# Start-up of the first batch: ScalarE-assisted split of the transposed input, LoRA rows broadcast through TensorE, and an FFN schedule for batch 0 that begins two pairs earlier

A Trainium2 kernel in raw Bass, reviewed for correctness before it was run.

## The reference

~~~python
import numpy as np
import jax
import jax.numpy as jnp
def _softmax(x, axis=-1):
    return jax.nn.softmax(x, axis=axis)
def _gelu(x):
    return jax.nn.gelu(x, approximate=True)
def _silu(x):
    return jax.nn.silu(x)
def _sigmoid(x):
    return jax.nn.sigmoid(x)
def _layernorm(x, axis=-1, eps=1e-05):
    m = jnp.mean(x, axis=axis, keepdims=True)
    v = jnp.var(x, axis=axis, keepdims=True)
    return (x - m) / jnp.sqrt(v + eps)
def _scatter_add(tgt, idx, src, axis=0):
    return tgt.at[idx].add(src)
def _segment_sum(src, seg, n):
    return jax.ops.segment_sum(src, seg, n)
kernel_name = 'mk_prb_d1_jaxref_r4_e9b5a7'
def setup_inputs(seed: int=0):
    np.random.seed(seed)
    _w = jnp.asarray
    def _L0_attn_setup():
        import jax, jax.numpy as jnp
        import numpy as np
        D_MODEL = 256
        N_HEAD = 16
        SEQ = 512
        BATCH = 2
        key = jax.random.key(seed)
        x = jax.random.normal(key, (BATCH, SEQ, D_MODEL), dtype=jnp.float32)
        return {'x': x}
    _L0_attn_in = _L0_attn_setup()
    def _L0_ffn_setup():
        import jax, jax.numpy as jnp
        import numpy as np
        LORA_DIM = 16
        LORA_TOKEN_INDEX = 1
        B, S, D, H = (4, 512, 256, 1024)
        key = jax.random.key(seed)
        ks = jax.random.split(key, 6)
        x = jax.random.normal(ks[0], (B, S, D), dtype=jnp.float32)
        W1 = jax.random.normal(ks[1], (H, D), dtype=jnp.float32) * 0.02
        b1 = jnp.zeros((H,), dtype=jnp.float32)
        W2 = jax.random.normal(ks[2], (D, H), dtype=jnp.float32) * 0.02
        b2 = jnp.zeros((D,), dtype=jnp.float32)
        scale = jnp.asarray(0.001, dtype=jnp.float32)
        return {'x': x, 'W1': W1, 'b1': b1, 'W2': W2, 'b2': b2, 'scale': scale}
    _L0_ffn_in = _L0_ffn_setup()
    _d = {'L0_attn_x': _L0_attn_in['x'], 'L0_ffn_W1': _L0_ffn_in['W1'], 'L0_ffn_b1': _L0_ffn_in['b1'], 'L0_ffn_W2': _L0_ffn_in['W2'], 'L0_ffn_b2': _L0_ffn_in['b2'], 'L0_ffn_scale': _L0_ffn_in['scale']}
    _x0 = _d['L0_attn_x']
    _d['L0_attn_x'] = jax.random.normal(jax.random.fold_in(jax.random.key(seed), 1), (8, 1024, 256), dtype=_x0.dtype)
    del _x0
    return _d
def reference(L0_attn_x, L0_ffn_W1, L0_ffn_b1, L0_ffn_W2, L0_ffn_b2, L0_ffn_scale):
    def _L0_attn_ref(x):
        import jax, jax.numpy as jnp
        import numpy as np
        D_MODEL = 256
        N_HEAD = 16
        SEQ = 512
        BATCH = 2
        B, S, D = x.shape
        H = N_HEAD
        hd = D // H
        qkv = x.reshape(B, S, H, hd).transpose(0, 2, 1, 3)
        q = k = v = qkv
        w = jnp.einsum('bhqd,bhkd->bhqk', q, k) / jnp.sqrt(jnp.asarray(hd, x.dtype))
        causal = jnp.tril(jnp.ones((S, S), dtype=bool))
        mask_value = jnp.finfo(w.dtype).min
        w = jnp.where(causal[None, None, :, :], w, mask_value)
        w = jax.nn.softmax(w, axis=-1)
        out = jnp.einsum('bhqk,bhkd->bhqd', w, v)
        return out.transpose(0, 2, 1, 3).reshape(B, S, D)
    def _L0_ffn_ref(x, W1, b1, W2, b2, scale):
        import jax, jax.numpy as jnp
        import numpy as np
        LORA_DIM = 16
        LORA_TOKEN_INDEX = 1
        B, S, D, H = (4, 512, 256, 1024)
        Bx, Sx, Dx = x.shape
        Hx = W1.shape[0]
        lt = jax.lax.dynamic_slice_in_dim(x, LORA_TOKEN_INDEX, LORA_DIM, axis=1)
        even = lt[:, ::2, :]
        odd = lt[:, 1::2, :]
        m1 = (even[:, :4, :, None] * odd[:, :4, None, :]).reshape(Bx, Hx, Dx)
        m2 = (even[:, 4:, :, None] * odd[:, 4:, None, :]).reshape(Bx, Dx, Hx)
        h = jnp.einsum('bsd,hd->bsh', x, W1) + scale * jnp.einsum('bsd,bhd->bsh', x, m1) + b1
        h = jax.nn.gelu(h, approximate=False)
        out = jnp.einsum('bsh,oh->bso', h, W2) + scale * jnp.einsum('bsh,boh->bso', h, m2) + b2
        return out
    x = L0_attn_x
    xn = _layernorm(x, axis=-1)
    x = x + _L0_attn_ref(xn) + _L0_ffn_ref(xn, L0_ffn_W1, L0_ffn_b1, L0_ffn_W2, L0_ffn_b2, L0_ffn_scale)
    return x
_drawn_inputs = setup_inputs
def setup_inputs(seed=0):
    import zlib
    import numpy as np
    out = dict(_drawn_inputs(seed))
    spreads = {'L0_ffn_b1': (0.0, 0.313), 'L0_ffn_b2': (0.0, 0.1)}
    factors = {}
    for name, (base, spread) in spreads.items():
        noise = np.random.default_rng([zlib.crc32(name.encode()), seed]).standard_normal(out[name].shape)
        drawn = base * np.exp(spread * noise) if base else spread * noise
        out[name] = jnp.asarray(drawn.astype(out[name].dtype))
    for name, factor in factors.items():
        out[name] = (out[name] * factor).astype(out[name].dtype)
    return out
~~~

## The kernel before

This version passed the check below.

~~~python
from contextlib import ExitStack
import concourse.bass as bass
from concourse import mybir
FP32 = mybir.dt.float32
FP32R = mybir.dt.float32r
FP16 = mybir.dt.float16
I32 = mybir.dt.int32
ALU = mybir.AluOpType
ACT = mybir.ActivationFunctionType
B, S, D, HID = 8, 1024, 256, 1024
P = 128
HEADS, HD = 16, 16
NT = S // P
DT = D // P
MT = HID // P
BANK = 512
GH = 4
GROUPS = HEADS // GH
VW = 32
QSCALE = 1024.0
EXP_SCALE = HD ** -0.5 / QSCALE ** 2
EPS = 1e-5
CHUNK = 512
TB = CHUNK // P
NLORA = 4
HEAD_ROWS = 4 * HD
SLOTS = [
    [(0, 0, 512)],
    [(1, 128, 384), (3, 384, 128)],
    [(0, 512, 512)],
    [(2, 256, 256), (6, 768, 256)],
    [(1, 512, 512)],
    [(4, 512, 512)],
    [(2, 512, 512)],
    [(5, 640, 384), (7, 896, 128)],
    [(3, 512, 512)],
]
NS = len(SLOTS)
HALF_DONE = (3, NS - 1)
SEQ = NS * GROUPS
ALL = B * SEQ
RING = 3
assert all(sum(n for _, _, n in segs) == BANK for segs in SLOTS)
assert sum(n for segs in SLOTS for _, _, n in segs) == sum(S - P * kb for kb in range(NT))
def columns(i):
    at = 0
    for kb, q0, n in SLOTS[i]:
        yield kb, q0, n, at, q0 == kb * P
        at += n
DIAG = [sum(c[4] for c in columns(i)) for i in range(NS)]
def masks_before(slot):
    return 2 * (slot // NS * sum(DIAG) + sum(DIAG[:slot % NS]))
PAIRS = SEQ // 2
BETWEEN = {
    2: [("ffn2", 0, 0, 0, 6)],
    11: [("ffn2", 1, 0, 0, 6)],
}
BEHIND = {
    0: [("ffn1", 0, 0, 1)],
    1: [("ffn1", 0, 1, MT)],
    2: [("ffn2", 0, 0, 6, 12)],
    3: [("ffn2", 0, 0, 12, 18)],
    4: [("ffn2", 0, 0, 18, 24)],
    5: [("ffn2", 0, 1, 0, 6)],
    6: [("ffn2", 0, 1, 6, 11), ("xn", 0)],
    7: [("ffn2", 0, 1, 11, 16), ("xn", 1)],
    8: [("ffn2", 0, 1, 16, 20), ("xn", 2)],
    9: [("ffn2", 0, 1, 20, 24), ("xn", 3)],
    10: [("ffn1", 1, 0, MT)],
    11: [("ffn2", 1, 0, 6, 12)],
    12: [("ffn2", 1, 0, 12, 18)],
    13: [("ffn2", 1, 0, 18, 24)],
    14: [("ffn2", 1, 1, 0, 6)],
    15: [("ffn2", 1, 1, 6, 12)],
    16: [("ffn2", 1, 1, 12, 18)],
    17: [("ffn2", 1, 1, 18, 24)],
}
FIRST_BETWEEN = {**BETWEEN, 2: [], 3: [("ffn2", 0, 0, 0, 6)]}
FIRST_BEHIND = {
    **BEHIND,
    0: [],
    1: [],
    2: [("ffn1", 0, 0, MT)],
    3: [("ffn2", 0, 0, 6, 12)],
    4: [("ffn2", 0, 0, 12, 18)],
    5: [("ffn2", 0, 0, 18, 24)],
    6: [("ffn2", 0, 1, 0, 6), ("xn", 0)],
    7: [("ffn2", 0, 1, 6, 12), ("xn", 1)],
    8: [("ffn2", 0, 1, 12, 18), ("xn", 2)],
    9: [("ffn2", 0, 1, 18, 24), ("xn", 3)],
}
def bursts(b):
    return (1, 10) if b else (2, 10)
FFN2_PASSES = 3 * MT
LN_STATS, LN_RSTD, LN_APPLY, ADD_B2 = 2, 3, (3, 4), (5, 7)
SCALE_ODD, ADD_M1, SPLIT_XT, SPLIT_M1, ADD_M2, COPY_V, SPLIT_M2 = 10, 10, 11, 13, 15, 16, (17, 0)
PIECES = 4
XT_USES = 4
EARLY = (4, 2)
GELUS = 4
def early_before(b, c):
    return sum(EARLY) * b + sum(EARLY[:c])
def work_of(table, b, p):
    for what, *arg in table.get(p, ()):
        if what != "xn" or b + 1 < B:
            yield what, b + (what == "xn"), *arg
def between(b, p):
    return work_of(BETWEEN if b else FIRST_BETWEEN, b, p)
def behind(b, p):
    return work_of(BEHIND if b else FIRST_BEHIND, b, p)
def heads_of(g):
    return slice(2 * GH * (g // 2) + g % 2, 2 * GH * (g // 2 + 1), 2)
def _uses():
    pieces = [("xn", 0, u) for u in range(XT_USES)]
    for b in range(B):
        for p in range(PAIRS):
            for what, of, *key in (*between(b, p), *behind(b, p)):
                if what == "ffn1":
                    pieces += [(what, of, key[0], m) for m in range(*key[1:])]
                elif what == "xn" or key[3] == FFN2_PASSES:
                    pieces.append((what, of, *key[:2]))
    bank, had, end = {}, [0, 0], {}
    for piece in pieces:
        what, b, *key = piece
        at = sum(key) % 2 if what == "ffn1" else key[1] if what == "ffn2" else key[0] % 2 if b == 0 else 0
        bank[piece] = at, had[at]
        had[at] += 1
        end[piece] = len(end)
    return {piece: (*bank[piece], end[piece]) for piece in bank}
USE = _uses()
assert len(USE) == XT_USES * B + B * (2 * MT + 2 * DT)
STACK_DMAS = 2 + GH
STORE_DMAS = 3
QUARTERS = P // VW
OUT_DMAS = QUARTERS * DT * 2
def attention_ffn(nc, x, w1t, w2t, b1, b2, scale, out):
    ctx = ExitStack()
    with ctx:
        def sb(name, shape, dt=FP32):
            return ctx.enter_context(nc.sbuf_tensor(name, shape, dt))
        def pb(name, shape):
            return ctx.enter_context(nc.psum_tensor(name, shape, FP32))
        def sem(name):
            return ctx.enter_context(nc.semaphore(name))
        k_dram = nc.dram_tensor("k_dram", [B, HEADS, HD, 2, S], FP16, kind="Internal").ap()
        q_dram = nc.dram_tensor("q_dram", [B, HEADS, HD, 2, 2, S], FP16, kind="Internal").ap()
        even_dram = nc.dram_tensor("even_dram", [B, 2 * NLORA, D], FP32, kind="Internal").ap()
        q_stack = sb("q_stack", [P, 2, 2, S], FP16)
        k_stack = sb("k_stack", [P, 2, 2, S], FP16)
        probs = sb("probs", [P, RING, GH, BANK])
        v_ones = sb("v_ones", [P, NT, HEADS, VW])
        xn = sb("xn", [P, NT, D])
        xt_w2 = sb("xt_w2", [P, DT * S])
        xt = xt_w2[:, :].rearrange("p (t s) -> p t s", t=DT)
        w2 = xt_w2[:, :].rearrange("p (t o) -> p t o", t=MT)
        w1 = sb("w1", [P, DT, HID])
        xt_hi = sb("xt_hi", [P, DT, S], FP32R)
        xt_lo = sb("xt_lo", [P, DT, S], FP32R)
        xt_pair = sb("xt_pair", [P, 2, DT, S], FP16)
        w1_hi = sb("w1_hi", [P, DT, HID], FP32R)
        w1_lo = sb("w1_lo", [P, DT, HID], FP32R)
        w2_hi = sb("w2_hi", [P, MT, D], FP32R)
        w2_lo = sb("w2_lo", [P, MT, D], FP32R)
        gelu = sb("gelu", [P, GELUS, CHUNK])
        g_hi = sb("g_hi", [P, MT, CHUNK], FP32R)
        g_lo = sb("g_lo", [P, MT, CHUNK], FP32R)
        even = sb("even", [P, 2 * NLORA, D])
        odd = sb("odd", [P, DT, 2 * NLORA])
        acc = sb("acc", [P, 2, DT, S // VW, VW])
        o_sb = sb("o_sb", [P, BANK])
        rden = sb("rden", [P, BANK // VW, 1])
        o_norm = sb("o_norm", [P, BANK // VW, HD])
        stats = sb("stats", [P, NT, 6])
        mean_var = sb("mean_var", [P, NT, 2])
        var_eps = sb("var_eps", [P, NT, 1])
        rstd = sb("rstd", [P, NT, 1])
        newton = sb("newton", [P, NT, 1])
        ident = sb("ident", [P, P])
        b1_sb = sb("b1_sb", [P, MT])
        b2_sb = sb("b2_sb", [P, DT, VW])
        scale_sb = sb("scale_sb", [P, 1])
        scores = pb("scores", [P, 2, 2 * BANK])
        o_ps = pb("o_ps", [P, 2, BANK])
        work = pb("work", [P, 2, BANK])
        consts_in, b1_in = sem("consts_in"), sem("b1_in")
        ident_zero, ident_made, v_ones_made = sem("ident_zero"), sem("ident_made"), sem("v_ones_made")
        x_in = [sem(f"x_in{i}") for i in range(4)]
        acc_in, w1_in, w2_in = sem("acc_in"), sem("w1_in"), sem("w2_in")
        stacks_in = [sem("stacks_in0"), sem("stacks_in1")]
        even_out, even_in, out_stored = sem("even_out"), sem("even_in"), sem("out_stored")
        xn_half_ready = sem("xn_half_ready")
        pair_out = [sem(f"pair_out{t}") for t in range(DT)]
        scores_ready, exp_done, masked, pv_done = sem("scores_ready"), sem("exp_done"), sem("masked"), sem("pv_done")
        o_evac = [sem("o_evac0"), sem("o_evac1")]
        work_ready = sem("work_ready")
        work_free = [sem("work_free0"), sem("work_free1")]
        g_split, m2_added, gelu_early = sem("g_split"), sem("m2_added"), sem("gelu_early")
        w1_ready, w2_ready = sem("w1_ready"), sem("w2_ready")
        xn_ready, pair_ready, xt_split, v_ready = sem("xn_ready"), sem("pair_ready"), sem("xt_split"), sem("v_ready")
        o_added, ffn_added, w2_half_free = sem("o_added"), sem("ffn_added"), sem("w2_half_free")
        chain = sem("chain")
        block = ctx.enter_context(nc.Block())
        def x_quarter(eng, b, i):
            blocks = slice(NT // 4 * i, NT // 4 * (i + 1))
            eng.dma_start(xn[:, blocks, :], x[b, :, :].rearrange("(t p) d -> p t d", p=P)[:, blocks, :])\
               .then_inc(x_in[i], 16)
        def acc_quarter(eng, b, j):
            eng.dma_start(acc[VW * j:VW * (j + 1), b % 2, :, :, :],
                          x[b, :, :].rearrange("(a r) (t j c) -> j r t a c", r=VW, t=DT, j=QUARTERS)[j]).then_inc(acc_in, 16)
        def q_part(eng, b, t, part):
            heads = slice(HEADS // DT * t, HEADS // DT * (t + 1))
            eng.dma_start(q_dram[b, heads, :, :, part, :].rearrange("h c a s -> (h c) a s"),
                          xt_pair[:, part, t, :].unsqueeze(1).broadcast_to([P, 2, S])).then_inc(pair_out[t], 16)
        def stacks_half(eng, b, g, h):
            rows = slice(HEAD_ROWS * h, HEAD_ROWS * (h + 1))
            eng.dma_start(q_stack[rows, g % 2, :, :],
                          q_dram[b, heads_of(g), :, :, :, :].rearrange("(u h) c a e s -> h (c a e) u s", h=2)[h])\
               .then_inc(stacks_in[g % 2], 16)
            for u in range(GH // 2):
                eng.dma_start(k_stack[rows, g % 2, u, :],
                              k_dram[b, heads_of(g), :, :, :].rearrange("(u h) c a s -> u h (c a) s", h=2)[u, h]
                              .unsqueeze(1).broadcast_to([2 * HD, 2, S])).then_inc(stacks_in[g % 2], 16)
        @block.sync
        def _(sp):
            def load_x(b):
                for i in range(4):
                    x_quarter(sp, b, i)
            def load_acc(b):
                for j in range(QUARTERS):
                    acc_quarter(sp, b, j)
            def store_acc(b, half, t):
                sp.wait_ge(o_added, 2 * (GROUPS * b + 2 * t + 1) + half + 1)
                sp.wait_ge(ffn_added, 2 * DT * b + DT * half + t + 1)
                rows = slice(BANK // VW * half, BANK // VW * (half + 1))
                for j in range(QUARTERS):
                    sp.dma_start(out[b, :, :].rearrange("(a r) (t j c) -> j r t a c", r=VW, t=DT, j=QUARTERS)[j, :, t, rows, :],
                                 acc[VW * j:VW * (j + 1), b % 2, t, rows, :]).then_inc(out_stored, 16)
            def load_w1():
                sp.dma_start(w1[:, :, :], w1t.rearrange("(t p) h -> p t h", p=P)).then_inc(w1_in, 16)
            def load_w2():
                sp.dma_start(w2, w2t.rearrange("(t p) o -> p t o", p=P)).then_inc(w2_in, 16)
            def store_even(b):
                sp.dma_start(even_dram[b, :, :], xn[1:1 + 4 * NLORA:2, 0, :]).then_inc(even_out, 16)
            def load_even(b):
                sp.wait_ge(even_out, 16 * b + 16)
                sp.dma_start(even[:, :, :], even_dram[b, :, :].partition_broadcast(P)).then_inc(even_in, 16)
            def store_k(b, t):
                heads = slice(HEADS // DT * t, HEADS // DT * (t + 1))
                sp.wait_ge(pair_ready, DT * b + t + 1)
                sp.dma_start(k_dram[b, heads, :, :, :].rearrange("h c a s -> (h c) a s"),
                             xt_pair[:, :, t, :]).then_inc(pair_out[t], 16)
            def store_heads(b, t):
                store_k(b, t)
                for part in range(2):
                    q_part(sp, b, t, part)
            def load_stacks(b, g):
                sp.wait_ge(pair_out[g // 2], 16 * STORE_DMAS * (b + 1))
                for h in range(2):
                    stacks_half(sp, b, g, h)
            def scored(slots):
                sp.wait_ge(scores_ready, 2 * slots)
            x_quarter(sp, 0, 0)
            x_quarter(sp, 0, 2)
            load_w1()
            sp.wait_ge(xn_half_ready, 1)
            store_even(0)
            store_k(0, 0)
            q_part(sp, 0, 0, 0)
            sp.wait_ge(pair_out[0], 16 * STORE_DMAS)
            stacks_half(sp, 0, 0, 0)
            load_even(0)
            store_heads(0, 1)
            load_stacks(0, 1)
            sp.wait_ge(xt_split, 1)
            load_w2()
            for b in range(B):
                more = b + 1 < B
                if more:
                    sp.wait_ge(v_ready, GROUPS * (b + 1))
                    load_x(b + 1)
                    sp.wait_ge(w1_ready, b + 1)
                    load_w1()
                if b:
                    store_acc(b - 1, 1, 1)
                scored(SEQ * b + NS)
                load_stacks(b, 2)
                if more:
                    if b:
                        sp.wait_ge(out_stored, 16 * OUT_DMAS * b)
                    load_acc(b + 1)
                    sp.wait_ge(xn_ready, b + 2)
                    store_even(b + 1)
                    sp.wait_ge(m2_added, b + 1)
                    load_even(b + 1)
                store_acc(b, 0, 0)
                scored(SEQ * b + 2 * NS)
                load_stacks(b, 3)
                if more:
                    store_heads(b + 1, 0)
                    store_heads(b + 1, 1)
                    sp.wait_ge(xt_split, b + 2)
                    load_w2()
                    scored(SEQ * b + 3 * NS)
                    load_stacks(b + 1, 0)
                store_acc(b, 1, 0)
                store_acc(b, 0, 1)
                if more:
                    scored(SEQ * (b + 1))
                    load_stacks(b + 1, 1)
            store_acc(B - 1, 1, 1)
            sp.wait_ge(out_stored, 16 * OUT_DMAS * B)
        @block.gpsimd
        def _(pool):
            pool.memset(ident[:, :], 0.0).then_inc(ident_zero, 1)
            pool.memset(v_ones[:, :, :, HD:HD + 1], 1.0)
            pool.memset(v_ones[:, :, :, HD + 1:VW], 0.0).then_inc(v_ones_made, 1)
            pool.wait_ge(ident_zero, 1)
            pool.affine_select(out=ident[:, :], in_=ident[:, :], compare_op=ALU.not_equal, fill=1.0, base=0,
                               pattern=[[-1, P]], channel_multiplier=1).then_inc(ident_made, 1)
            for slot in range(ALL):
                if not DIAG[slot % NS]:
                    continue
                for half in range(2):
                    pool.wait_ge(exp_done, 2 * slot + half + 1)
                    for _, _, _, at, diagonal in columns(slot % NS):
                        if diagonal:
                            blk = probs[:, slot % RING, 2 * half:2 * half + 2, at:at + P]
                            pool.affine_select(out=blk, in_=blk, compare_op=ALU.is_ge, fill=0.0, base=0,
                                               pattern=[[0, 2], [1, P]], channel_multiplier=-1).then_inc(masked, 1)
        @block.scalar
        def _(act):
            def exps(slot):
                for half in range(2):
                    act.wait_ge(scores_ready, 2 * slot + half + 1)
                    act.activation(probs[:, slot % RING, 2 * half:2 * half + 2, :].rearrange("p h q -> p (h q)"),
                                   scores[:, half, :], ACT.Exp, scale=EXP_SCALE).then_inc(exp_done, 1)
            def copy_v(g):
                act.copy(v_ones[:, :, heads_of(g), 0:HD],
                         xn[:, :, :].rearrange("p t (h d) -> p t h d", h=HEADS)[:, :, heads_of(g), :]).then_inc(v_ready, 1)
            def gelus(b, c):
                for m in range(MT):
                    bank, had, end = USE["ffn1", b, c, m]
                    done = MT * (2 * b + c) + m
                    if m < EARLY[c]:
                        act.wait_ge(work_free[bank], had + 1)
                        act.activation(gelu[:, m % GELUS, :], gelu[:, m % GELUS, :], ACT.Gelu,
                                       bias=b1_sb[:, m:m + 1]).then_inc(gelu_early, 1)
                        continue
                    act.wait_ge(work_ready, end + 1)
                    act.wait_ge(g_split, done + 1 - GELUS)
                    act.activation(gelu[:, m % GELUS, :], work[:, bank, :], ACT.Gelu,
                                   bias=b1_sb[:, m:m + 1]).then_inc(work_free[bank], 1)
            x_quarter(act, 0, 1)
            x_quarter(act, 0, 3)
            act.dma_start(scale_sb[:, :], scale.partition_broadcast(P)).then_inc(consts_in, 16)
            act.dma_start(b1_sb[:, :], b1).then_inc(b1_in, 16)
            for j in range(QUARTERS):
                act.dma_start(b2_sb[VW * j:VW * (j + 1), :, :],
                              b2.rearrange("(t j c) -> j t c", t=DT, j=QUARTERS)[j].partition_broadcast(VW))\
                   .then_inc(consts_in, 16)
                acc_quarter(act, 0, j)
            act.wait_ge(xn_ready, 1)
            act.wait_ge(v_ones_made, 1)
            copy_v(0)
            act.wait_ge(pair_ready, 1)
            q_part(act, 0, 0, 1)
            copy_v(1)
            act.wait_ge(pair_out[0], 16 * STORE_DMAS)
            stacks_half(act, 0, 0, 1)
            copy_v(2)
            copy_v(3)
            exps(0)
            exps(1)
            act.wait_ge(b1_in, 16)
            for b in range(B):
                for p in range(PAIRS):
                    slot = SEQ * b + 2 * p
                    for ahead in (slot + 2, slot + 3):
                        if ahead < ALL:
                            exps(ahead)
                    if p in bursts(b):
                        gelus(b, bursts(b).index(p))
        @block.tensor
        def _(pe):
            def bank_for(*piece):
                bank, had, _ = USE[piece]
                if had:
                    pe.wait_ge(work_free[bank], had)
                return bank
            def scores_of(slot):
                b, g, i = slot // SEQ, slot // NS % GROUPS, slot % NS
                if i == 0:
                    pe.wait_ge(stacks_in[g % 2], 16 * STACK_DMAS * (2 * b + g // 2 + 1))
                for half in range(2):
                    if 2 * slot + half >= 2:
                        pe.wait_ge(exp_done, 2 * slot + half - 1)
                    for kb, q0, n, at, _ in columns(i):
                        for h in range(2):
                            rows = slice(HEAD_ROWS * h, HEAD_ROWS * (h + 1))
                            last = pe.matmul(scores[:, half, h * BANK + at:h * BANK + at + n],
                                             k_stack[rows, g % 2, half, kb * P:(kb + 1) * P],
                                             q_stack[rows, g % 2, half, q0:q0 + n], start=at == 0, stop=True,
                                             skip_group_check=True)
                    last.then_inc(scores_ready, 1)
            def times_v(slot):
                b, g, i = slot // SEQ, slot // NS % GROUPS, slot % NS
                if i == 0:
                    pe.wait_ge(v_ready, GROUPS * b + g + 1)
                pe.wait_ge(exp_done, 2 * slot + 2)
                masks = masks_before(slot) + DIAG[i]
                for kb, q0, n, at, diagonal in columns(i):
                    half = q0 // BANK
                    if diagonal:
                        masks += 1
                        pe.wait_ge(masked, masks)
                    if kb == 0 and slot >= NS:
                        pe.wait_ge(o_evac[half], GROUPS * b + g)
                    for j in range(GH):
                        last = pe.matmul(o_ps[VW * j:VW * (j + 1), half, q0 % BANK:q0 % BANK + n],
                                         v_ones[:, kb, heads_of(g).start + 2 * j, :], probs[:, slot % RING, j, at:at + n],
                                         start=kb == 0, stop=True, skip_group_check=True)
                last.then_inc(pv_done, 1)
            def ffn1(b, c, first, until):
                tok = slice(CHUNK * c, CHUNK * (c + 1))
                if c == 0 and first == 0:
                    pe.wait_ge(w1_ready, b + 1)
                    pe.wait_ge(xt_split, b + 1)
                for m in range(first, until):
                    hid = slice(P * m, P * (m + 1))
                    bank = bank_for("ffn1", b, c, m)
                    passes = [(w, xx, t) for t in range(DT) for w, xx in ((w1_hi, xt_hi), (w1_hi, xt_lo), (w1_lo, xt_hi))]
                    for n, (w, xx, t) in enumerate(passes):
                        last = pe.matmul(work[:, bank, :], w[:, t, hid], xx[:, t, tok],
                                         start=n == 0, stop=n == len(passes) - 1)
                    last.then_inc(work_ready, 1)
            def ffn2(b, c, t, first, until):
                if first == 0 and t == 0:
                    pe.wait_ge(w2_ready, 2 * b + 1)
                bank = bank_for("ffn2", b, c, t) if first == 0 else USE["ffn2", b, c, t][0]
                cols = slice(P * t, P * (t + 1))
                passes = [(gg, w, m) for m in range(MT) for gg, w in ((g_hi, w2_hi), (g_lo, w2_hi), (g_hi, w2_lo))]
                for n in range(first, until):
                    gg, w, m = passes[n]
                    if t == 0 and n % 3 == 0:
                        pe.wait_ge(g_split, MT * (2 * b + c) + m + 1)
                    if t == 0 and n == FFN2_PASSES // 2:
                        pe.wait_ge(w2_ready, 2 * b + 2)
                    last = pe.matmul(work[:, bank, :], w[:, m, cols], gg[:, m, :],
                                     start=n == 0, stop=n == FFN2_PASSES - 1)
                    if (c, t, n) == (1, 1, FFN2_PASSES // 2 - 1):
                        last.then_inc(w2_half_free, 1)
                if until == FFN2_PASSES:
                    last.then_inc(work_ready, 1)
            def transpose_xn(b, u):
                if b == 0 and u == 0:
                    pe.wait_ge(xn_half_ready, 1)
                else:
                    pe.wait_ge(xn_ready, b + 1)
                bank = bank_for("xn", b, u)
                for t in range(BANK // P):
                    last = pe.transpose(work[:, bank, P * t:P * (t + 1)],
                                        xn[:, 4 * (u % 2) + t, P * (u // 2):P * (u // 2 + 1)], ident[:, :])
                last.then_inc(work_ready, 1)
            pe.wait_ge(ident_made, 1)
            for u in range(XT_USES):
                transpose_xn(0, u)
            scores_of(0)
            scores_of(1)
            for b in range(B):
                for p in range(PAIRS):
                    slot = SEQ * b + 2 * p
                    if slot + 2 < ALL:
                        scores_of(slot + 2)
                    end = (b, p) == (B - 1, PAIRS - 1)
                    if not end:
                        times_v(slot)
                        times_v(slot + 1)
                    for what, of, *arg in between(b, p):
                        ffn2(of, *arg)
                    if slot + 3 < ALL:
                        scores_of(slot + 3)
                    for what, of, *arg in behind(b, p):
                        if what == "ffn1":
                            ffn1(of, *arg)
                        elif what == "ffn2":
                            ffn2(of, *arg)
                        else:
                            transpose_xn(of, *arg)
                    if end:
                        times_v(slot)
                        times_v(slot + 1)
        @block.vector
        def _(dve):
            links = [0]
            def link(ins):
                links[0] += 1
                ins.then_inc(chain, 1)
                dve.wait_ge(chain, links[0])
            def ln_stats(b):
                for t in range(NT):
                    if t % (NT // 4) == 0:
                        dve.wait_ge(x_in[t // (NT // 4)], 16 * b + 16)
                    ins = dve.bn_stats(stats[:, t, :], xn[:, t, :])
                link(ins)
                for t in range(NT):
                    ins = dve.bn_aggr(mean_var[:, t, :], stats[:, t, :])
                link(ins)
            def ln_rstd():
                link(dve.tensor_scalar(var_eps[:, :, :], mean_var[:, :, 1:2], EPS, None, ALU.add))
                link(dve.tensor_scalar(newton[:, :, :].bitcast(I32), var_eps[:, :, :].bitcast(I32), 1, None,
                                       ALU.logical_shift_right))
                link(dve.tensor_scalar(rstd[:, :, :].bitcast(I32), newton[:, :, :].bitcast(I32), -1.0,
                                       float(0x5F3759DF), ALU.mult, ALU.add))
                for _ in range(3):
                    link(dve.scalar_tensor_tensor(newton[:, :, :], rstd[:, :, :], -0.5, rstd[:, :, :], ALU.mult, ALU.mult))
                    link(dve.tensor_tensor(newton[:, :, :], newton[:, :, :], var_eps[:, :, :], ALU.mult))
                    link(dve.scalar_tensor_tensor(rstd[:, :, :], newton[:, :, :], 1.5, rstd[:, :, :], ALU.add, ALU.mult))
            def ln_apply(half, done):
                for t in range(NT // 2 * half, NT // 2 * (half + 1)):
                    ins = dve.tensor_scalar(xn[:, t, :], xn[:, t, :], mean_var[:, t, 0:1], rstd[:, t, :],
                                            ALU.subtract, ALU.mult)
                if done is not None:
                    ins.then_inc(done, 1)
            def evac_xt(b, u):
                bank, _, end = USE["xn", b, u]
                dve.wait_ge(work_ready, end + 1)
                dve.tensor_copy(xt[:, u // 2, BANK * (u % 2):BANK * (u % 2 + 1)], work[:, bank, :])\
                   .then_inc(work_free[bank], 1)
            def evacuated(*piece):
                bank, had, _ = USE[piece]
                dve.wait_ge(work_free[bank], had + 1)
            def split_pair(b, t):
                evacuated("xn", b, 2 * t)
                evacuated("xn", b, 2 * t + 1)
                dve.wait_ge(pair_out[t], 16 * STORE_DMAS * b)
                link(dve.tensor_scalar(xt_pair[:, 0, t, :], xt[:, t, :], QSCALE, None, ALU.mult))
                dve.scalar_tensor_tensor(xt_pair[:, 1, t, :], xt[:, t, :], QSCALE, xt_pair[:, 0, t, :],
                                         ALU.mult, ALU.subtract).then_inc(pair_ready, 1)
            def split(hi, lo, full, done):
                link(dve.tensor_copy(hi, full))
                dve.tensor_tensor(lo, full, hi.bitcast(FP32), ALU.subtract).then_inc(done, 1)
            def scale_odd():
                rows = xt[:, :, 2:2 + 4 * NLORA:2]
                link(dve.tensor_scalar(odd[:, :, :], rows, scale_sb[:, 0:1], None, ALU.mult))
            def split_pieces(hi, lo, full, done, count=PIECES):
                n = hi.shape[1] // count
                pieces = [slice(n * i, n * (i + 1)) for i in range(count)]
                for cols in pieces:
                    ins = dve.tensor_copy(hi[:, cols], full[:, cols])
                link(ins)
                for cols in pieces:
                    ins = dve.tensor_tensor(lo[:, cols], full[:, cols], hi[:, cols].bitcast(FP32), ALU.subtract)
                ins.then_inc(done, 1)
            def split_xt():
                split_pieces(xt_hi[:, :, :].rearrange("p t s -> p (t s)"), xt_lo[:, :, :].rearrange("p t s -> p (t s)"),
                             xt_w2[:, :], xt_split)
            def copy_v(g):
                dve.tensor_copy(v_ones[:, :, heads_of(g), 0:HD],
                                xn[:, :, :].rearrange("p t (h d) -> p t h d", h=HEADS)[:, :, heads_of(g), :])\
                   .then_inc(v_ready, 1)
            def add_m1(b):
                dve.wait_ge(w1_in, 16 * b + 16)
                dve.wait_ge(even_in, 16 * b + 16)
                for t in range(DT):
                    for i in range(NLORA):
                        part = w1[:, t, D * i:D * (i + 1)]
                        ins = dve.scalar_tensor_tensor(part, even[:, i, :], odd[:, t, i:i + 1], part, ALU.mult, ALU.add)
                link(ins)
            def split_m1():
                split_pieces(w1_hi[:, :, :].rearrange("p t h -> p (t h)"), w1_lo[:, :, :].rearrange("p t h -> p (t h)"),
                             w1[:, :, :].rearrange("p t h -> p (t h)"), w1_ready)
            def add_m2(b):
                dve.wait_ge(w2_in, 16 * b + 16)
                step = HID // D
                cols = D // NLORA
                w2_v = w2.rearrange("p (c t) o -> p c t o", t=DT)
                for t in range(DT):
                    for i in range(NLORA):
                        part = w2_v[:, :, t, cols * i:cols * (i + 1)]
                        ins = dve.scalar_tensor_tensor(
                            part, even[:, NLORA + i, :].rearrange("p (a c) -> p c a", c=step),
                            odd[:, t, NLORA + i:NLORA + i + 1], part, ALU.mult, ALU.add)
                ins.then_inc(m2_added, 1)
                dve.wait_ge(m2_added, b + 1)
            def split_m2(half):
                rows = slice(MT // 2 * half, MT // 2 * (half + 1))
                split_pieces(w2_hi[:, rows, :].rearrange("p t o -> p (t o)"), w2_lo[:, rows, :].rearrange("p t o -> p (t o)"),
                             w2[:, rows, :].rearrange("p t o -> p (t o)"), w2_ready, PIECES // 2)
            def add_b2(b, t):
                dve.wait_ge(acc_in, 16 * QUARTERS * (b + 1))
                part = acc[:, b % 2, t, :, :]
                link(dve.tensor_tensor(part, part, b2_sb[:, t, :].unsqueeze(1).broadcast_to([P, S // VW, VW]), ALU.add))
            def evac_o(slot):
                b, g, half = slot // SEQ, slot // NS % GROUPS, HALF_DONE.index(slot % NS)
                dve.wait_ge(pv_done, slot + 1)
                dve.transpose(o_sb[:, :], o_ps[:, half, :]).then_inc(o_evac[half], 1)
                dve.wait_ge(o_evac[half], slot // NS + 1)
                o_t = o_sb[:, :].rearrange("p (a c) -> p a c", c=VW)
                link(dve.reciprocal(rden[:, :, :], o_t[:, :, HD:HD + 1]))
                link(dve.tensor_tensor(o_norm[:, :, :], o_t[:, :, 0:HD],
                                       rden[:, :, :].broadcast_to([P, BANK // VW, HD]), ALU.mult))
                part = acc[:, b % 2, g // 2, BANK // VW * half:BANK // VW * (half + 1), HD * (g % 2):HD * (g % 2 + 1)]
                dve.tensor_tensor(part, part, o_norm[:, :, :], ALU.add).then_inc(o_added, 1)
                dve.wait_ge(o_added, 2 * (slot // NS) + half + 1)
            def add_ffn(b, c, t):
                bank, _, end = USE["ffn2", b, c, t]
                dve.wait_ge(work_ready, end + 1)
                dve.transpose(o_sb[:, :], work[:, bank, :]).then_inc(work_free[bank], 1)
                evacuated("ffn2", b, c, t)
                part = acc[:, b % 2, t, CHUNK // VW * c:CHUNK // VW * (c + 1), :]
                dve.tensor_tensor(part, part, o_sb[:, :].rearrange("p (a c) -> p a c", c=VW), ALU.add)\
                   .then_inc(ffn_added, 1)
                dve.wait_ge(ffn_added, 2 * DT * b + DT * c + t + 1)
            def copy_early(b, c, first, until):
                for m in range(first, min(until, EARLY[c])):
                    bank, _, end = USE["ffn1", b, c, m]
                    dve.wait_ge(work_ready, end + 1)
                    dve.tensor_copy(gelu[:, m % GELUS, :], work[:, bank, :]).then_inc(work_free[bank], 1)
            def split_gelu(b, c):
                for m in range(MT):
                    if m < EARLY[c]:
                        dve.wait_ge(gelu_early, early_before(b, c) + m + 1)
                    else:
                        evacuated("ffn1", b, c, m)
                    split(g_hi[:, m, :], g_lo[:, m, :], gelu[:, m % GELUS, :], g_split)
            dve.wait_ge(v_ones_made, 1)
            ln_stats(0)
            ln_rstd()
            ln_apply(0, xn_half_ready)
            ln_apply(1, xn_ready)
            for t in range(DT):
                for half in range(2):
                    dve.wait_ge(work_ready, 2 * t + half + 1)
                    tok = slice(BANK * half, BANK * (half + 1))
                    link(dve.tensor_scalar(xt_pair[:, 0, t, tok], work[:, half, :], QSCALE, None, ALU.mult))
                    ins = dve.scalar_tensor_tensor(xt_pair[:, 1, t, tok], work[:, half, :], QSCALE,
                                                   xt_pair[:, 0, t, tok], ALU.mult, ALU.subtract)
                ins.then_inc(pair_ready, 1)
                for half in range(2):
                    evac_xt(0, 2 * t + half)
            dve.wait_ge(consts_in, 16 * (1 + QUARTERS))
            for u in range(XT_USES):
                evacuated("xn", 0, u)
            scale_odd()
            split_xt()
            add_m1(0)
            split_m1()
            for b in range(B):
                more = b + 1 < B
                for p in range(PAIRS):
                    slot = SEQ * b + 2 * p
                    end = (b, p) == (B - 1, PAIRS - 1)
                    def evac_slots():
                        for s in (slot, slot + 1):
                            if s % NS in HALF_DONE:
                                evac_o(s)
                    if p == SPLIT_M2[0] and more:
                        dve.wait_ge(w2_half_free, b + 1)
                        split_m2(0)
                    if b == 0 and p == 0:
                        add_m2(0)
                    if b == 0 and p == 1:
                        for t in range(DT):
                            add_b2(0, t)
                    if p not in bursts(b) and not end:
                        evac_slots()
                    if p == SPLIT_M2[1] and b or (b, p) == (0, 1):
                        split_m2(1 if b else 0)
                    for what, of, *arg in behind(b, p):
                        if what == "ffn1":
                            copy_early(of, *arg)
                            if arg[2] == MT:
                                split_gelu(of, arg[0])
                        elif what == "ffn2" and arg[3] == FFN2_PASSES:
                            add_ffn(of, *arg[:2])
                        elif what == "xn":
                            evac_xt(of, *arg)
                            if arg[0] == 1:
                                split_pair(of, 0)
                    if b == 0 and p == bursts(b)[0]:
                        split_m2(1)
                    if p in bursts(b) or end:
                        evac_slots()
                    if more:
                        if p == bursts(b)[1]:
                            split_pair(b + 1, 1)
                        if p == LN_STATS:
                            ln_stats(b + 1)
                        if p == LN_RSTD:
                            ln_rstd()
                        if p == LN_APPLY[0]:
                            ln_apply(0, None)
                        if p == LN_APPLY[1]:
                            ln_apply(1, xn_ready)
                        if p in ADD_B2:
                            add_b2(b + 1, ADD_B2.index(p))
                        if p == SCALE_ODD:
                            scale_odd()
                        if p == SPLIT_XT:
                            split_xt()
                        if p == COPY_V:
                            for g in range(GROUPS - 1):
                                copy_v(g)
                        if p == ADD_M1:
                            add_m1(b + 1)
                        if p == SPLIT_M1:
                            split_m1()
                        if p == PAIRS - 1:
                            copy_v(GROUPS - 1)
                        if p == ADD_M2:
                            add_m2(b + 1)
def kernel(**inputs):
    import numpy as np
    import concourse.bacc as bacc
    from concourse.bass_utils import run_bass_kernel_spmd
    nc = bacc.Bacc("TRN2", target_bir_lowering=False, num_devices=1)
    arrays = {
        "x": np.ascontiguousarray(inputs["L0_attn_x"]),
        "w1t": np.ascontiguousarray(np.transpose(inputs["L0_ffn_W1"])),
        "w2t": np.ascontiguousarray(np.transpose(inputs["L0_ffn_W2"])),
        "b1": np.ascontiguousarray(np.transpose(np.reshape(inputs["L0_ffn_b1"], (MT, P)))),
        "b2": np.reshape(inputs["L0_ffn_b2"], (D,)),
        "scale": np.reshape(inputs["L0_ffn_scale"], (1,)),
    }
    args = [nc.dram_tensor(n, a.shape, mybir.dt.from_np(a.dtype), kind="ExternalInput").ap() for n, a in arrays.items()]
    args.append(nc.dram_tensor("out", (B, S, D), FP32, kind="ExternalOutput").ap())
    attention_ffn(nc, *args)
    r = run_bass_kernel_spmd(nc, [arrays], core_ids=[0])
    return r.results[0]["out"]
~~~

## The change

The change shortens the prologue of batch 0. The four transposes get a bank each (`work` and the still idle `o_ps`). ScalarE takes the fp16 high half and the evacuation to `xt`, and the even LoRA rows are broadcast by one-hot matmuls into `scores` instead of a round trip through DRAM. With the inputs ready sooner, the first FFN burst moves from pair 2 to pair 0 and the later pieces are spread over pairs 1 to 9. The first accumulator load moves from the ScalarE queue to the sync queue, behind the more urgent loads.

~~~diff
--- before.py
+++ after.py
@@ -74,24 +74,24 @@
     15: [("ffn2", 1, 1, 6, 12)],
     16: [("ffn2", 1, 1, 12, 18)],
     17: [("ffn2", 1, 1, 18, 24)],
 }
-FIRST_BETWEEN = {**BETWEEN, 2: [], 3: [("ffn2", 0, 0, 0, 6)]}
+FIRST_BETWEEN = {**BETWEEN, 1: [("ffn2", 0, 0, 0, 6)], 2: []}
 FIRST_BEHIND = {
     **BEHIND,
-    0: [],
-    1: [],
-    2: [("ffn1", 0, 0, MT)],
-    3: [("ffn2", 0, 0, 6, 12)],
-    4: [("ffn2", 0, 0, 12, 18)],
-    5: [("ffn2", 0, 0, 18, 24)],
-    6: [("ffn2", 0, 1, 0, 6), ("xn", 0)],
-    7: [("ffn2", 0, 1, 6, 12), ("xn", 1)],
-    8: [("ffn2", 0, 1, 12, 18), ("xn", 2)],
-    9: [("ffn2", 0, 1, 18, 24), ("xn", 3)],
+    0: [("ffn1", 0, 0, MT)],
+    1: [("ffn2", 0, 0, 6, 12)],
+    2: [("ffn2", 0, 0, 12, 18)],
+    3: [("ffn2", 0, 0, 18, 24)],
+    4: [("ffn2", 0, 1, 0, 6)],
+    5: [("ffn2", 0, 1, 6, 12)],
+    6: [("ffn2", 0, 1, 12, 15), ("xn", 0)],
+    7: [("ffn2", 0, 1, 15, 18), ("xn", 1)],
+    8: [("ffn2", 0, 1, 18, 21), ("xn", 2)],
+    9: [("ffn2", 0, 1, 21, 24), ("xn", 3)],
 }
 def bursts(b):
-    return (1, 10) if b else (2, 10)
+    return (1, 10) if b else (0, 10)
 FFN2_PASSES = 3 * MT
 LN_STATS, LN_RSTD, LN_APPLY, ADD_B2 = 2, 3, (3, 4), (5, 7)
 SCALE_ODD, ADD_M1, SPLIT_XT, SPLIT_M1, ADD_M2, COPY_V, SPLIT_M2 = 10, 10, 11, 13, 15, 16, (17, 0)
 PIECES = 4
@@ -110,9 +110,9 @@
     return work_of(BEHIND if b else FIRST_BEHIND, b, p)
 def heads_of(g):
     return slice(2 * GH * (g // 2) + g % 2, 2 * GH * (g // 2 + 1), 2)
 def _uses():
-    pieces = [("xn", 0, u) for u in range(XT_USES)]
+    pieces = []
     for b in range(B):
         for p in range(PAIRS):
             for what, of, *key in (*between(b, p), *behind(b, p)):
                 if what == "ffn1":
@@ -121,15 +121,15 @@
                     pieces.append((what, of, *key[:2]))
     bank, had, end = {}, [0, 0], {}
     for piece in pieces:
         what, b, *key = piece
-        at = sum(key) % 2 if what == "ffn1" else key[1] if what == "ffn2" else key[0] % 2 if b == 0 else 0
+        at = sum(key) % 2 if what == "ffn1" else key[1] if what == "ffn2" else 0
         bank[piece] = at, had[at]
         had[at] += 1
         end[piece] = len(end)
     return {piece: (*bank[piece], end[piece]) for piece in bank}
 USE = _uses()
-assert len(USE) == XT_USES * B + B * (2 * MT + 2 * DT)
+assert len(USE) == XT_USES * (B - 1) + B * (2 * MT + 2 * DT)
 STACK_DMAS = 2 + GH
 STORE_DMAS = 3
 QUARTERS = P // VW
 OUT_DMAS = QUARTERS * DT * 2
@@ -188,8 +188,10 @@
         acc_in, w1_in, w2_in = sem("acc_in"), sem("w1_in"), sem("w2_in")
         stacks_in = [sem("stacks_in0"), sem("stacks_in1")]
         even_out, even_in, out_stored = sem("even_out"), sem("even_in"), sem("out_stored")
         xn_half_ready = sem("xn_half_ready")
+        first_t, first_hi, first_lo, first_xt = sem("first_t"), sem("first_hi"), sem("first_lo"), sem("first_xt")
+        first_rows, first_even = sem("first_rows"), sem("first_even")
         pair_out = [sem(f"pair_out{t}") for t in range(DT)]
         scores_ready, exp_done, masked, pv_done = sem("scores_ready"), sem("exp_done"), sem("masked"), sem("pv_done")
         o_evac = [sem("o_evac0"), sem("o_evac1")]
         work_ready = sem("work_ready")
@@ -199,8 +201,9 @@
         xn_ready, pair_ready, xt_split, v_ready = sem("xn_ready"), sem("pair_ready"), sem("xt_split"), sem("v_ready")
         o_added, ffn_added, w2_half_free = sem("o_added"), sem("ffn_added"), sem("w2_half_free")
         chain = sem("chain")
         block = ctx.enter_context(nc.Block())
+        first_bank = [work[:, 0, :], work[:, 1, :], o_ps[:, 0, :], o_ps[:, 1, :]]
         def x_quarter(eng, b, i):
             blocks = slice(NT // 4 * i, NT // 4 * (i + 1))
             eng.dma_start(xn[:, blocks, :], x[b, :, :].rearrange("(t p) d -> p t d", p=P)[:, blocks, :])\
                .then_inc(x_in[i], 16)
@@ -241,9 +244,9 @@
                 sp.dma_start(w2, w2t.rearrange("(t p) o -> p t o", p=P)).then_inc(w2_in, 16)
             def store_even(b):
                 sp.dma_start(even_dram[b, :, :], xn[1:1 + 4 * NLORA:2, 0, :]).then_inc(even_out, 16)
             def load_even(b):
-                sp.wait_ge(even_out, 16 * b + 16)
+                sp.wait_ge(even_out, 16 * b)
                 sp.dma_start(even[:, :, :], even_dram[b, :, :].partition_broadcast(P)).then_inc(even_in, 16)
             def store_k(b, t):
                 heads = slice(HEADS // DT * t, HEADS // DT * (t + 1))
                 sp.wait_ge(pair_ready, DT * b + t + 1)
@@ -261,19 +264,17 @@
                 sp.wait_ge(scores_ready, 2 * slots)
             x_quarter(sp, 0, 0)
             x_quarter(sp, 0, 2)
             load_w1()
-            sp.wait_ge(xn_half_ready, 1)
-            store_even(0)
             store_k(0, 0)
             q_part(sp, 0, 0, 0)
             sp.wait_ge(pair_out[0], 16 * STORE_DMAS)
             stacks_half(sp, 0, 0, 0)
-            load_even(0)
+            sp.wait_ge(xt_split, 1)
+            load_w2()
             store_heads(0, 1)
             load_stacks(0, 1)
-            sp.wait_ge(xt_split, 1)
-            load_w2()
+            load_acc(0)
             for b in range(B):
                 more = b + 1 < B
                 if more:
                     sp.wait_ge(v_ready, GROUPS * (b + 1))
@@ -336,8 +337,12 @@
                                    scores[:, half, :], ACT.Exp, scale=EXP_SCALE).then_inc(exp_done, 1)
             def copy_v(g):
                 act.copy(v_ones[:, :, heads_of(g), 0:HD],
                          xn[:, :, :].rearrange("p t (h d) -> p t h d", h=HEADS)[:, :, heads_of(g), :]).then_inc(v_ready, 1)
+            def copy_even(half):
+                act.wait_ge(first_rows, half + 1)
+                act.copy(even[:, NLORA * half:NLORA * (half + 1), :].rearrange("p i d -> p (i d)"), scores[:, half, :])\
+                   .then_inc(first_even, 1)
             def gelus(b, c):
                 for m in range(MT):
                     bank, had, end = USE["ffn1", b, c, m]
                     done = MT * (2 * b + c) + m
@@ -357,19 +362,24 @@
             for j in range(QUARTERS):
                 act.dma_start(b2_sb[VW * j:VW * (j + 1), :, :],
                               b2.rearrange("(t j c) -> j t c", t=DT, j=QUARTERS)[j].partition_broadcast(VW))\
                    .then_inc(consts_in, 16)
-                acc_quarter(act, 0, j)
-            act.wait_ge(xn_ready, 1)
-            act.wait_ge(v_ones_made, 1)
-            copy_v(0)
+            for u in range(XT_USES):
+                act.wait_ge(first_t, u + 1)
+                act.activation(xt_pair[:, 0, u // 2, BANK * (u % 2):BANK * (u % 2 + 1)], first_bank[u], ACT.Copy,
+                               scale=QSCALE).then_inc(first_hi, 1)
             act.wait_ge(pair_ready, 1)
             q_part(act, 0, 0, 1)
-            copy_v(1)
+            for u in range(XT_USES):
+                act.wait_ge(first_lo, u + 1)
+                act.copy(xt[:, u // 2, BANK * (u % 2):BANK * (u % 2 + 1)], first_bank[u]).then_inc(first_xt, 1)
+            copy_even(0)
             act.wait_ge(pair_out[0], 16 * STORE_DMAS)
             stacks_half(act, 0, 0, 1)
-            copy_v(2)
-            copy_v(3)
+            copy_even(1)
+            act.wait_ge(v_ones_made, 1)
+            for g in range(GROUPS):
+                copy_v(g)
             exps(0)
             exps(1)
             act.wait_ge(b1_in, 16)
             for b in range(B):
@@ -451,28 +461,39 @@
                         last.then_inc(w2_half_free, 1)
                 if until == FFN2_PASSES:
                     last.then_inc(work_ready, 1)
             def transpose_xn(b, u):
-                if b == 0 and u == 0:
-                    pe.wait_ge(xn_half_ready, 1)
-                else:
-                    pe.wait_ge(xn_ready, b + 1)
+                pe.wait_ge(xn_ready, b + 1)
                 bank = bank_for("xn", b, u)
                 for t in range(BANK // P):
                     last = pe.transpose(work[:, bank, P * t:P * (t + 1)],
                                         xn[:, 4 * (u % 2) + t, P * (u // 2):P * (u // 2 + 1)], ident[:, :])
                 last.then_inc(work_ready, 1)
             pe.wait_ge(ident_made, 1)
             for u in range(XT_USES):
-                transpose_xn(0, u)
+                pe.wait_ge(xn_half_ready if u == 0 else xn_ready, 1)
+                for t in range(BANK // P):
+                    last = pe.transpose(first_bank[u][:, P * t:P * (t + 1)],
+                                        xn[:, 4 * (u % 2) + t, P * (u // 2):P * (u // 2 + 1)], ident[:, :])
+                last.then_inc(first_t, 1)
+            for i in range(2 * NLORA):
+                row = 2 * i + 1
+                last = pe.matmul(scores[:, i // NLORA, D * (i % NLORA):D * (i % NLORA + 1)],
+                                 ident[:, row:row + 1].broadcast_to([P, P]), xn[:, 0, :], start=i % 2 == 0, stop=True,
+                                 skip_group_check=True)
+                if i % NLORA == NLORA - 1:
+                    last.then_inc(first_rows, 1)
+            pe.wait_ge(first_even, 2)
             scores_of(0)
             scores_of(1)
             for b in range(B):
                 for p in range(PAIRS):
                     slot = SEQ * b + 2 * p
                     if slot + 2 < ALL:
                         scores_of(slot + 2)
                     end = (b, p) == (B - 1, PAIRS - 1)
+                    if slot == 0:
+                        pe.wait_ge(first_xt, XT_USES)
                     if not end:
                         times_v(slot)
                         times_v(slot + 1)
                     for what, of, *arg in between(b, p):
@@ -559,9 +580,12 @@
                                 xn[:, :, :].rearrange("p t (h d) -> p t h d", h=HEADS)[:, :, heads_of(g), :])\
                    .then_inc(v_ready, 1)
             def add_m1(b):
                 dve.wait_ge(w1_in, 16 * b + 16)
-                dve.wait_ge(even_in, 16 * b + 16)
+                if b:
+                    dve.wait_ge(even_in, 16 * b)
+                else:
+                    dve.wait_ge(first_even, 1)
                 for t in range(DT):
                     for i in range(NLORA):
                         part = w1[:, t, D * i:D * (i + 1)]
                         ins = dve.scalar_tensor_tensor(part, even[:, i, :], odd[:, t, i:i + 1], part, ALU.mult, ALU.add)
@@ -570,8 +594,10 @@
                 split_pieces(w1_hi[:, :, :].rearrange("p t h -> p (t h)"), w1_lo[:, :, :].rearrange("p t h -> p (t h)"),
                              w1[:, :, :].rearrange("p t h -> p (t h)"), w1_ready)
             def add_m2(b):
                 dve.wait_ge(w2_in, 16 * b + 16)
+                if b == 0:
+                    dve.wait_ge(first_even, 2)
                 step = HID // D
                 cols = D // NLORA
                 w2_v = w2.rearrange("p (c t) o -> p c t o", t=DT)
                 for t in range(DT):
@@ -627,21 +653,19 @@
             ln_stats(0)
             ln_rstd()
             ln_apply(0, xn_half_ready)
             ln_apply(1, xn_ready)
-            for t in range(DT):
-                for half in range(2):
-                    dve.wait_ge(work_ready, 2 * t + half + 1)
-                    tok = slice(BANK * half, BANK * (half + 1))
-                    link(dve.tensor_scalar(xt_pair[:, 0, t, tok], work[:, half, :], QSCALE, None, ALU.mult))
-                    ins = dve.scalar_tensor_tensor(xt_pair[:, 1, t, tok], work[:, half, :], QSCALE,
-                                                   xt_pair[:, 0, t, tok], ALU.mult, ALU.subtract)
-                ins.then_inc(pair_ready, 1)
-                for half in range(2):
-                    evac_xt(0, 2 * t + half)
+            for u in range(XT_USES):
+                tok = slice(BANK * (u % 2), BANK * (u % 2 + 1))
+                dve.wait_ge(first_hi, u + 1)
+                ins = dve.scalar_tensor_tensor(xt_pair[:, 1, u // 2, tok], first_bank[u], QSCALE,
+                                               xt_pair[:, 0, u // 2, tok], ALU.mult, ALU.subtract)
+                ins.then_inc(first_lo, 1)
+                if u % 2:
+                    dve.wait_ge(first_lo, u + 1)
+                    dve.sem_inc(pair_ready, 1)
             dve.wait_ge(consts_in, 16 * (1 + QUARTERS))
-            for u in range(XT_USES):
-                evacuated("xn", 0, u)
+            dve.wait_ge(first_xt, XT_USES)
             scale_odd()
             split_xt()
             add_m1(0)
             split_m1()
@@ -658,15 +682,16 @@
                         dve.wait_ge(w2_half_free, b + 1)
                         split_m2(0)
                     if b == 0 and p == 0:
                         add_m2(0)
+                        split_m2(0)
                     if b == 0 and p == 1:
                         for t in range(DT):
                             add_b2(0, t)
                     if p not in bursts(b) and not end:
                         evac_slots()
-                    if p == SPLIT_M2[1] and b or (b, p) == (0, 1):
-                        split_m2(1 if b else 0)
+                    if p == SPLIT_M2[1] and b:
+                        split_m2(1)
                     for what, of, *arg in behind(b, p):
                         if what == "ffn1":
                             copy_early(of, *arg)
                             if arg[2] == MT:
~~~

## The check

The check is the build for the chip, then a run in the instruction-level simulator with its race detector on. The run must end, and the outputs must be finite and agree with the reference within bounds. The ways it can end:

A. it passes
B. a data race: two accesses to the same memory (SBUF, PSUM or DRAM) that nothing orders, a PSUM bank conflict among them
C. a semaphore race: a wait that different increments can meet, or an increment or clear that is not ordered with a wait and can change what the wait sees
D. deadlock or hang: instructions wait on each other for ever, whether the build finds the cycle, the simulator stops, or the run times out
E. NaN or inf turns up in an output or on the way
F. wrong values: finite, but they differ from the reference by more than the check allows
G. a read of memory that was never written or still holds another tile's data, or an access out of bounds
H. the build refuses the kernel: no space, an operand or instruction that the hardware rules do not allow, or a check of the builder such as low-precision accumulation
I. the chip stops the program with an error

## The review, before the run

**Start-up banks.** PE fills `first_bank[u]` and raises `first_t`. ScalarE reads it and raises `first_hi`, VectorE reads it and raises `first_lo`, then ScalarE reads again and raises `first_xt`. Each bank has one user at a time. PE reuses `o_ps` and `work` only after `pe.wait_ge(first_xt, XT_USES)`, which precedes `times_v(0)` and the first `ffn1`. Safe.

**`pair_ready`.** `dve.sem_inc` follows `dve.wait_ge(first_lo, u + 1)` at u = 1 and 3, so both fp16 halves of that t have landed. `pair_out[0]` still gets three DMAs, 48. Safe.

**Even rows.** The stationary operand is column 2i+1 of `ident` with step 0, so each partition receives row 2i+1 of `xn[:, 0, :]`, matching the old slice `1:17:2`. `start=i % 2 == 0` clears each bank once; the second matmul finds clear bits and overwrites. PE waits `first_even` 2 before `scores_of(0)`. `load_x(1)` overwrites `xn` only after `v_ready` 4, and ScalarE raises that after waiting `first_rows` 2. `load_even(1)` follows `m2_added` 1. Counts `even_out >= 16*b` and `even_in >= 16*b` fit, as batch 0 no longer stores.

**`xt`/`w2` overlay.** `load_w2` waits `xt_split`, after `first_xt`. Safe.

**Schedule counts.** Batch 0, bank 0: ffn1 m=0,2,4,6 (had 0–3), ffn2 t=0 (4), xn 0–3 (5–8). Bank 1: m=1,3,5,7, then ffn2 t=1 (4). `work_ready` ends: ffn1 0–7, ffn2 t=0 is 8, xn0–2 are 9–11, ffn2 t=1 is 12, xn3 is 13, the order PE issues them. `w2_ready` reaches 2 in pair 0 and is needed in pair 2. No cycle found among PE, ScalarE and VectorE.

**Numerics.** Scaling by 1024 is exact and the low half comes from the same PSUM value. Safe.

**`acc_in`, the least trusted place.** Batch 0 raises it by 4 × 16 = 64 through `load_acc(0)`. VectorE waits for 64 in `add_b2(0, t)` at pair 1. `load_acc(1)` raises the same semaphore by another 64. Its only late gate on SP is `scored(SEQ * b + NS)`, that is `scores_ready >= 18`, reached by `scores_of(8)` at the start of PE's pair 3.

In the old schedule `ffn1` sat in pair 2. PE could not pass it without `work_free` from `copy_early`, which VectorE runs in its pair 2, after `add_b2(0, ...)` in pair 1. So the second load always followed the wait for 64.

In the new schedule `copy_early`, `split_gelu` and `split_m2(1)` all sit in VectorE's pair 0. Before `scores_of(8)`, PE waits in VectorE's pairs at most for `g_split` 6 and `w2_ready` 2, both from pair 0, and for `work_free`, which depends on the same pair. ScalarE's `gelus(0, 0)` also depends only on VectorE's pair 0, and the Pool masks do not wait on VectorE directly. PE's first need of VectorE's pair 1 is `o_evac[0]` at `times_v(9)` in pair 4, which is too late.

SP never waits on `acc_in` itself. Nothing orders `load_acc(1)` after VectorE's wait for 64, or after completion of `load_acc(0)`. The eight DMAs may be in flight together, and increments from the second group could fill the count while part of `acc[:, 0]` is still missing. The Trainium skill's "DMA: Bandwidth & Descriptors" says that DMAs on one queue do not complete in order and that two in flight on one semaphore can satisfy a wait early. Real timing would very likely hide this, but an ordering-based detector need not accept it. The other reused DMA semaphores (`x_in`, `w1_in`, `w2_in`, `even_out`, `even_in`, `stacks_in`, `pair_out`, `out_stored`) each have a consumer ordered before the next round.

**Smaller doubts.** The step-0 stationary operand and the standalone `sem_inc` must be accepted by the builder. ScalarE Copy with a scale into fp16 looks ordinary.

A 0.27, B 0.06, C 0.55, D 0.03, E 0.01, F 0.02, G 0.01, H 0.04, I 0.01

Forecast: C

## The result

The version failed with a semaphore race.

~~~text
SemaphoreRace: SP (I-94) increments semaphore 109:acc_in from 64 to 80 and is not ordered after DVE (I-9622)'s wait for it >= 64, which can be met by SP (I-75) (incremented it to 16), SP (I-76) (incremented it to 32), SP (I-77) (incremented it to 48), SP (I-78) (incremented it to 64) and also by SP (I-76) (incremented it to 32), SP (I-77) (incremented it to 48), SP (I-78) (incremented it to 64) and this update: on hardware the wait may pass after either.
~~~

## The repair

A later version passed the same check. Against the failing version:

~~~diff
--- before.py
+++ after.py
@@ -185,7 +185,8 @@
         consts_in, b1_in = sem("consts_in"), sem("b1_in")
         ident_zero, ident_made, v_ones_made = sem("ident_zero"), sem("ident_made"), sem("v_ones_made")
         x_in = [sem(f"x_in{i}") for i in range(4)]
-        acc_in, w1_in, w2_in = sem("acc_in"), sem("w1_in"), sem("w2_in")
+        acc_in = [sem("acc_in0"), sem("acc_in1")]
+        w1_in, w2_in = sem("w1_in"), sem("w2_in")
         stacks_in = [sem("stacks_in0"), sem("stacks_in1")]
         even_out, even_in, out_stored = sem("even_out"), sem("even_in"), sem("out_stored")
         xn_half_ready = sem("xn_half_ready")
@@ -209,7 +210,7 @@
                .then_inc(x_in[i], 16)
         def acc_quarter(eng, b, j):
             eng.dma_start(acc[VW * j:VW * (j + 1), b % 2, :, :, :],
-                          x[b, :, :].rearrange("(a r) (t j c) -> j r t a c", r=VW, t=DT, j=QUARTERS)[j]).then_inc(acc_in, 16)
+                          x[b, :, :].rearrange("(a r) (t j c) -> j r t a c", r=VW, t=DT, j=QUARTERS)[j]).then_inc(acc_in[b % 2], 16)
         def q_part(eng, b, t, part):
             heads = slice(HEADS // DT * t, HEADS // DT * (t + 1))
             eng.dma_start(q_dram[b, heads, :, :, part, :].rearrange("h c a s -> (h c) a s"),
@@ -613,7 +614,7 @@
                 split_pieces(w2_hi[:, rows, :].rearrange("p t o -> p (t o)"), w2_lo[:, rows, :].rearrange("p t o -> p (t o)"),
                              w2[:, rows, :].rearrange("p t o -> p (t o)"), w2_ready, PIECES // 2)
             def add_b2(b, t):
-                dve.wait_ge(acc_in, 16 * QUARTERS * (b + 1))
+                dve.wait_ge(acc_in[b % 2], 16 * QUARTERS * (b // 2 + 1))
                 part = acc[:, b % 2, t, :, :]
                 link(dve.tensor_tensor(part, part, b2_sb[:, t, :].unsqueeze(1).broadcast_to([P, S // VW, VW]), ALU.add))
             def evac_o(slot):
~~~

## Why

`acc_in` is raised only by `acc_quarter`, by 16 per DMA and four DMAs per batch. In the failing version the first four increments come from `load_acc(0)` in SP's prologue. They are I-75 to I-78 and take the semaphore from 0 to 64. The fifth, 64 to 80, is the first quarter of `load_acc(1)`, I-94. The waiter is `dve.wait_ge(acc_in, 16 * QUARTERS * (b + 1))` in `add_b2(0, t)`, which asks for 64. It stands in VectorE's pair 1 and is executed for both values of t. The message does not show which of the two is I-9622.

The alternative in the message is I-76, I-77, I-78 and I-94. That is also four times 16, while I-75 is still in flight. The wait would pass although one quarter of `acc[:, 0]` has not landed.

For b = 0, SP passes these gates before `load_acc(1)`:
- `v_ready` 4, from ScalarE's prologue.
- `w1_ready` 1, from VectorE's prologue.
- `scores_ready` 18, reached by `scores_of(8)` at the start of PE's pair 3.
- `pair_out[1]` 48, from `store_heads(0, 1)`.

The `out_stored` wait is skipped by `if b:`. SP never waits on `acc_in`.

Before the change, the `scores_ready` gate implied VectorE's pair 1. `ffn1` for chunk 0 of batch 0 stood in PE's pair 2. Its m = 2 piece needed `work_free[0]` from `copy_early`, which VectorE runs in its pair 2, after `add_b2(0, ...)` in pair 1. PE could therefore not reach `scores_of(8)` before the wait for 64 had passed.

The new tables and `bursts(0)` = `(0, 10)` move `copy_early` and `split_gelu` for that chunk, and `split_m2(1)`, into VectorE's pair 0. Before `scores_of(8)`, PE now needs from VectorE's pairs at most `g_split` 6 and `w2_ready` 2, both from pair 0, and `work_free[0]` 4 and `work_free[1]` 3, which depend on the same pair. Its first need of VectorE's pair 1 is `o_evac[0]` at `times_v(9)`, in pair 4. The indirect order is gone.

Later batches keep an order. For b ≥ 1, `sp.wait_ge(out_stored, 16 * OUT_DMAS * b)` means that every store of batch b − 1 has landed. The last of those stores waits for the last `ffn_added` of batch b − 1, in VectorE's pair 17, after `add_b2(b, ...)` in pairs 5 and 7 of the same batch.

The repair gives each buffer parity its own semaphore, `acc_in[b % 2]`, with the count `16 * QUARTERS * (b // 2 + 1)`. `load_acc(1)` then raises `acc_in[1]`, so only `load_acc(0)` can bring `acc_in[0]` to 64. The next user of `acc_in[0]` is `load_acc(2)`. It stands behind `out_stored` for batch 0 and so behind both waits for 64. The increment line, the wait line and the two declarations belong together. They cure the fault, because the wrong set of increments can no longer meet the wait.

The repair leaves alone the start-up banks, the one-hot matmuls into `scores`, the `first_*` semaphores, the `even_in` counts, `dve.sem_inc` and the new schedule. The repaired version passed with all of them, so they were not faults under this check.

A version with only the move of `acc_quarter` from ScalarE to SP, or only the new schedule, is not among the runs shown. The runs also do not show how often the early pass would occur.

## On a chip

It could do harm: if the wait passed early, `add_b2` would add to a quarter of `acc` that is still incomplete, and the late DMA would then overwrite the result without b2. The Trainium skill's "DMA: Bandwidth & Descriptors" reports exactly such early passes on trn2 when two DMAs in flight share one semaphore. That this kernel's timing would produce one is not shown; the second load is issued only after `scores_of(8)` in PE's pair 3.

## The review in hindsight

The review named the semaphore, the two loads and the wait, and its most likely letter was right. The deciding step was asking what orders `load_acc(1)` after VectorE's wait for 64, instead of stopping at the count of 64, which is correct. It followed the only late gate, `scores_ready >= 18`, back to `scores_of(8)` in PE's pair 3. It then listed what PE needs from VectorE before that point in the old and the new schedule. The sentence "PE's first need of VectorE's pair 1 is `o_evac[0]` at `times_v(9)` in pair 4, which is too late" settles the matter.

There is one gap. For `acc_in` the review works out only the first two loads and does not say why later batches are safe. The lines `if b:` and `sp.wait_ge(out_stored, 16 * OUT_DMAS * b)` show it: the gate that orders every later load is skipped in batch 0. Quoting them would have explained why the message concerns 64 to 80, and would have pointed to the gate that protects the reuse of `acc_in[0]` in the repair.

## What to carry to other kernels

When work moves to an earlier place in a schedule, list for each semaphore that counts several DMA loads what orders the next load's increments after the previous load's wait. That order may run through another engine's dependence that the move removes, even when every count still fits. Give each buffer of a double buffer its own completion semaphore, and check that its next increments stand behind the gate that protects reuse of the buffer and that this gate follows every wait for the old count. Check the first trip separately wherever a gate is skipped by a condition such as `if b:`.
